# First full version of the sequence-mixer plus product-key FFN block in raw Bass: five engine programs with hand-placed semaphores

A Trainium2 kernel in raw Bass, reviewed for correctness before it was run.

## The reference

~~~python
import numpy as np
import jax
import jax.numpy as jnp
def _softmax(x, axis=-1):
    return jax.nn.softmax(x, axis=axis)
def _gelu(x):
    return jax.nn.gelu(x, approximate=True)
def _silu(x):
    return jax.nn.silu(x)
def _sigmoid(x):
    return jax.nn.sigmoid(x)
def _layernorm(x, axis=-1, eps=1e-05):
    m = jnp.mean(x, axis=axis, keepdims=True)
    v = jnp.var(x, axis=axis, keepdims=True)
    return (x - m) / jnp.sqrt(v + eps)
def _scatter_add(tgt, idx, src, axis=0):
    return tgt.at[idx].add(src)
def _segment_sum(src, seg, n):
    return jax.ops.segment_sum(src, seg, n)
kernel_name = 'mk_seq_postln_d1_jaxref_r8_af33ec'
def setup_inputs(seed: int=0):
    np.random.seed(seed)
    _w = jnp.asarray
    def _L0_attn_setup():
        import jax, jax.numpy as jnp
        import numpy as np
        B, S, D = (4, 512, 128)
        key = jax.random.key(seed)
        ks = jax.random.split(key, 7)
        scale = 1.0 / np.sqrt(D)
        return {'x': jax.random.normal(ks[0], (B, S, D), dtype=jnp.float32), 'W_in': jax.random.normal(ks[1], (D, D), dtype=jnp.float32) * scale, 'W_select': jax.random.normal(ks[2], (D, D), dtype=jnp.float32) * scale, 'W_gate': jax.random.normal(ks[3], (D, D), dtype=jnp.float32) * scale, 'W_out': jax.random.normal(ks[4], (D, D), dtype=jnp.float32) * scale, 'W_delta': jax.random.normal(ks[5], (D, D), dtype=jnp.float32) * scale, 'log_a': jax.random.normal(ks[6], (D,), dtype=jnp.float32) * 0.1}
    _L0_attn_in = _L0_attn_setup()
    def _L0_ffn_setup():
        import jax, jax.numpy as jnp
        import numpy as np
        TOPK = 8
        BN_EPS = 1e-05
        key = jax.random.key(seed)
        ks = jax.random.split(key, 5)
        b, n, d = (2, 128, 128)
        h, nk, kd = (8, 32, 128)
        ne = nk * nk
        scale = 0.02
        return {'inputs': jax.random.normal(ks[0], (b, n, d), jnp.float32), 'gamma': jnp.ones((d,), jnp.float32), 'beta': jnp.zeros((d,), jnp.float32), 'w_q': jax.random.normal(ks[1], (2 * h * kd, d), jnp.float32) * scale, 'keys': jax.random.normal(ks[2], (h, nk, 2, kd), jnp.float32) * scale, 'key_in': jax.random.normal(ks[3], (ne, d), jnp.float32) * scale, 'key_out': jax.random.normal(ks[4], (ne, d), jnp.float32) * scale}
    _L0_ffn_in = _L0_ffn_setup()
    _d = {'L0_attn_x': _L0_attn_in['x'], 'L0_attn_W_in': _L0_attn_in['W_in'], 'L0_attn_W_select': _L0_attn_in['W_select'], 'L0_attn_W_gate': _L0_attn_in['W_gate'], 'L0_attn_W_out': _L0_attn_in['W_out'], 'L0_attn_W_delta': _L0_attn_in['W_delta'], 'L0_attn_log_a': _L0_attn_in['log_a'], 'L0_ffn_gamma': _L0_ffn_in['gamma'], 'L0_ffn_beta': _L0_ffn_in['beta'], 'L0_ffn_w_q': _L0_ffn_in['w_q'], 'L0_ffn_keys': _L0_ffn_in['keys'], 'L0_ffn_key_in': _L0_ffn_in['key_in'], 'L0_ffn_key_out': _L0_ffn_in['key_out']}
    _x0 = _d['L0_attn_x']
    _d['L0_attn_x'] = jax.random.normal(jax.random.fold_in(jax.random.key(seed), 1), (4, 1024, 128), dtype=_x0.dtype)
    del _x0
    return _d
def reference(L0_attn_x, L0_attn_W_in, L0_attn_W_select, L0_attn_W_gate, L0_attn_W_out, L0_attn_W_delta, L0_attn_log_a, L0_ffn_gamma, L0_ffn_beta, L0_ffn_w_q, L0_ffn_keys, L0_ffn_key_in, L0_ffn_key_out):
    def _L0_attn_ref(x, W_in, W_select, W_gate, W_out, W_delta, log_a):
        import jax, jax.numpy as jnp
        import numpy as np
        B, S, D = (4, 512, 128)
        a_base = jax.nn.sigmoid(log_a).astype(x.dtype)
        delta = jnp.maximum(jax.nn.softplus(jnp.einsum('bsd,ed->bse', x, W_delta)), 0.0001)
        decay = jnp.exp(-delta * a_base)
        update = jax.nn.sigmoid(jnp.einsum('bsd,ed->bse', x, W_select)) * jnp.tanh(jnp.einsum('bsd,ed->bse', x, W_in))
        gate = jax.nn.sigmoid(jnp.einsum('bsd,ed->bse', x, W_gate))
        def step(state, inputs):
            dec_t, upd_t = inputs
            state = dec_t * state + upd_t
            return (state, state)
        init = jnp.zeros((x.shape[0], x.shape[2]), dtype=x.dtype)
        _, states = jax.lax.scan(step, init, (decay.transpose(1, 0, 2), update.transpose(1, 0, 2)))
        states = states.transpose(1, 0, 2)
        out = gate * states
        y = jnp.einsum('bsd,ed->bse', out, W_out)
        return y
    def _L0_ffn_ref(inputs, gamma, beta, w_q, keys, key_in, key_out):
        import jax, jax.numpy as jnp
        import numpy as np
        TOPK = 8
        BN_EPS = 1e-05
        b, n, d = inputs.shape
        h, nk, _, kd = keys.shape
        k = TOPK
        x = inputs.reshape(b * n, d)
        mu = jnp.mean(x, axis=0)
        var = jnp.mean(jnp.square(x - mu), axis=0)
        xn = (x - mu) * jax.lax.rsqrt(var + BN_EPS) * gamma + beta
        q = (xn @ w_q.T).reshape(b, n, 2, h, kd).transpose(2, 0, 1, 3, 4)
        sim = jnp.einsum('pbnhd,hkpd->pbnhk', q, keys)
        s, i = jax.lax.top_k(sim, k)
        sx, sy = (s[0], s[1])
        ix, iy = (i[0], i[1])
        all_scores = (sx[..., :, None] + sy[..., None, :]).reshape(b, n, h, k * k)
        all_idx = (ix[..., :, None] * nk + iy[..., None, :]).reshape(b, n, h, k * k)
        scores, pk = jax.lax.top_k(all_scores, k)
        idx = jnp.take_along_axis(all_idx, pk, axis=-1)
        w_down = key_in[idx]
        w_up = key_out[idx]
        o = jnp.einsum('bnd,bnhkd->bnhk', inputs, w_down)
        o = jax.nn.gelu(o, approximate=False) * jax.nn.softmax(scores, axis=-1)
        return jnp.einsum('bnhk,bnhkd->bnd', o, w_up)
    x = L0_attn_x
    x = _layernorm(x + _L0_attn_ref(x, L0_attn_W_in, L0_attn_W_select, L0_attn_W_gate, L0_attn_W_out, L0_attn_W_delta, L0_attn_log_a), axis=-1)
    x = _layernorm(x + _L0_ffn_ref(x, L0_ffn_gamma, L0_ffn_beta, L0_ffn_w_q, L0_ffn_keys, L0_ffn_key_in, L0_ffn_key_out), axis=-1)
    return x
_drawn_inputs = setup_inputs
def setup_inputs(seed=0):
    import zlib
    import numpy as np
    out = dict(_drawn_inputs(seed))
    spreads = {'L0_ffn_gamma': (1.0, 0.6), 'L0_ffn_beta': (0.0, 0.8)}
    factors = {'L0_attn_log_a': 7.388,
     'L0_ffn_w_q': 8.0,
     'L0_ffn_keys': 8.0,
     'L0_ffn_key_in': 8.0,
     'L0_ffn_key_out': 8.0}
    for name, (base, spread) in spreads.items():
        noise = np.random.default_rng([zlib.crc32(name.encode()), seed]).standard_normal(out[name].shape)
        drawn = base * np.exp(spread * noise) if base else spread * noise
        out[name] = jnp.asarray(drawn.astype(out[name].dtype))
    for name, factor in factors.items():
        out[name] = (out[name] * factor).astype(out[name].dtype)
    return out
~~~

## The kernel

A first version; none has passed the check yet.

The kernel runs the gated recurrent mixer, a layernorm, batch-normalised product-key top-8 routing, the expert FFN and a final layernorm in one launch. The recurrence uses the vector scan on transposed activations. Query and key weights are folded into one score matrix, and the top 8 of 64 pairs come from 20 sufficient candidates whose expert code is packed above the halves of the exponentials. One-hot fp16 matmuls scatter the softmax weights into a dense expert-by-token matrix, so the expert lookup becomes dense matmuls. Every engine is software-pipelined over chunks of four token tiles, ordered by monotone semaphores.

~~~python
from contextlib import ExitStack
import concourse.bass as bass
from concourse import mybir
ALU = mybir.AluOpType
ACT = mybir.ActivationFunctionType
AX_X = mybir.AxisListType.X
F32 = mybir.dt.float32
F16 = mybir.dt.float16
U16 = mybir.dt.uint16
U32 = mybir.dt.uint32
I32 = mybir.dt.int32
P = 128
LN_EPS = 1e-5
BN_EPS = 1e-5
W_SCALE = 2.0 ** 14
REPLACED = -3.0e38
CODE_BASE = 128
def seqffn_kernel(nc, x, w_in, w_select, w_gate, w_out, w_delta, log_a, gamma, beta, w_q, keys,
                  key_in, key_out, out):
    B, S, D = x.shape
    H, NK, _, KD = keys.shape
    NE = NK * NK
    TOPK = 8
    T = B * S // P
    CH = 4
    CW = CH * P
    NCH = T // CH
    HALVES = S // CW
    ROWS = 2 * H
    NCAND = 20
    SL = H * TOPK
    JL, JH = 4, NK // 4
    assert D == P and KD == P and NK == 32 and H == 8 and NE == JH * P
    x_v = x.rearrange("b (n p) d -> p (b n) d", p=P)
    out_v = out.rearrange("b (n p) d -> p (b n) d", p=P)
    with ExitStack() as ctx:
        def sb(name, shape, dt=F32):
            return ctx.enter_context(nc.sbuf_tensor(name, shape, dt))
        def sem(name):
            return ctx.enter_context(nc.semaphore(name))
        psum = ctx.enter_context(nc.psum_tensor("psum", [P, 8 * 512], F32))
        def bank(i):
            return psum[:, i * 512:(i + 1) * 512]
        ident = sb("ident", [P, P])
        ident16 = sb("ident16", [P, P], F16)
        iota_i = sb("iota_i", [P, 2, NK, 2], I32)
        iota = sb("iota", [P, 2, NK, 2], F16)
        eps = sb("eps", [P, 1])
        cols = sb("cols", [P, 3])
        a_base = sb("a_base", [P, 1])
        neg_a = sb("neg_a", [P, 1])
        nat = sb("nat", [P, 17, P])
        trn = sb("trn", [P, 17, P])
        wq = sb("wq", [P, ROWS, P])
        ko = sb("ko", [P, JH, P])
        msim = sb("msim", [P, ROWS * NK])
        xs = sb("xs", [P, 2, CH, P])
        shared = sb("shared", [P, 9, 2, CW])
        xT, absd, lnd, sp, decay, tin, sel, gate, states = (shared[:, i] for i in range(9))
        st1 = sb("st1", [P, T, 6])
        mv1 = sb("mv1", [P, T, 2])
        rstd1 = sb("rstd1", [P, T])
        x1 = sb("x1", [P, T, P])
        x1T = sb("x1T", [P, (T + 2) * P])
        bst = sb("bst", [P, NCH, 6])
        bmv = sb("bmv", [P, 2])
        bsd = sb("bsd", [P, 1])
        bsc = sb("bsc", [P, 2])
        xn = sb("xn", [P, 2, P])
        sims = sb("sims", [P, 2, ROWS, NK])
        vals = sb("vals", [P, ROWS, TOPK])
        idx = sb("idx", [P, ROWS, TOPK], U32)
        ixf = sb("ixf", [P, H, TOPK])
        cand = sb("cand", [P, H, NCAND])
        code = sb("code", [P, H, NCAND])
        top = sb("top", [P, H, TOPK])
        dif = sb("dif", [P, H, NCAND])
        ex = sb("ex", [P, H * NCAND])
        marked = sb("marked", [P, H, NCAND])
        words = sb("words", [P, 2, H, NCAND])
        picked = sb("picked", [P, 2, H, TOPK])
        exk = sb("exk", [P, H, TOPK])
        zsum = sb("zsum", [P, H])
        zinv = sb("zinv", [P, H])
        wk = sb("wk", [P, H, TOPK])
        codes = sb("codes", [P, 2, SL], U16)
        lists = sb("lists", [P, 4, 2, SL], F16)
        listsT = sb("listsT", [P, 4, P], F16)
        hotx = sb("hotx", [P, 2, P // 2, NK, 2], F16)
        hoty = sb("hoty", [P, P // 2, NK, 2], F16)
        hotw = sb("hotw", [P, 2, 2, P // 2, NK, 2], F16)
        pev = shared[:, 0:4].rearrange("p a b w -> p (a b w)").rearrange("p (j t) -> p j t", j=NK)
        pt = sb("pt", [P, JH, CW])
        gl = shared[:, 4:8].rearrange("p a b w -> p (a b) w")
        zf = sb("zf", [P, CH, P])
        st2 = sb("st2", [P, CH, 6])
        mv2 = sb("mv2", [P, CH, 2])
        rstd2 = sb("rstd2", [P, CH])
        outb = sb("outb", [P, CH, P])
        words16 = words[:, :, :, :].rearrange("p w h c -> p w (h c)").bitcast(U16).rearrange(
            "p w (c s) -> p w c s", s=2)
        picked16 = picked[:, :, :, :].rearrange("p w h k -> p w (h k)").bitcast(U16).rearrange(
            "p w (k s) -> p w k s", s=2)
        ex16 = ex[:, :].bitcast(U16).rearrange("p (c s) -> p s c", s=2)
        exk16 = exk[:, :, :].rearrange("p h k -> p (h k)").bitcast(U16).rearrange(
            "p (k s) -> p s k", s=2)
        b_xT, b_delta, b_in, b_sel, b_gate, b_y1 = (bank(i) for i in range(6))
        b_w = (bank(6), bank(7))
        b_sim, b_g, b_y2 = bank(4), bank(5), bank(6)
        b_lists = bank(7)[:, 0:256].bitcast(F16)
        names = """ld_w ld_keys ld_rest ld_x0 ld_x1 c_ident c_iota c_misc
            w_trn w_evac m_mm m_evac c_cols c_nega
            xT_mm xT_evac z_delta z_in z_sel z_gate ln_done sp_raw sp_done decay_done tin_done
            sel_done gate_done upd_done scan_done gated y1_mm x1_sum st1_done mv1_done sd1 rstd1_done
            nrm x1T_mm x1T_evac bst_done x1_copy bmv_done bsd_done bsd_inv bsc_half bsc_mu bsc_done
            xn_done sim_mm sims_ready vals_done idx_done ixf_done cand_done top_done dif_done ex_done
            lo_done code_done marked_done hi_done picked_done exk_done codes_done z_done zinv_done
            wk_done whi_done wlo_done conv_done lists_mm lists_evac hoty_done hot_done hotlo_done
            p_mm p_evac relaid g_mm gelu_done a_done y2_mm zf_done st2_done mv2_done sd2 rstd2_done
            out_done stored""".split()
        s = {n: sem(n) for n in names}
        class Sems:
            pass
        block = ctx.enter_context(nc.Block())
        def wait(eng, name, value):
            if isinstance(value, int) and value <= 0:
                return
            eng.wait_ge(s[name], value)
        def hold(eng, name, value):
            if not isinstance(value, int):
                value = eng.snap(value)
                eng.wait_ge(s[name], 1)
            wait(eng, name, value)
        @block.sync
        def _(sp_eng):
            for n, w in enumerate((w_delta, w_in, w_select, w_gate, w_out)):
                sp_eng.dma_start(nat[:, n, :], w).then_inc(s["ld_w"], 16)
            with sp_eng.Fori(0, B) as b:
                for k in range(HALVES):
                    if True:
                        sp_eng.wait_ge(s["x1_sum"], b * 2 + 0)
                        sp_eng.wait_ge(s["xT_mm"], b * 2 + 0)
                    sp_eng.dma_start(xs[:, k, :, :], x_v[:, bass.ds(b * (2 * CH) + k * CH, CH), :]).then_inc(
                        s[f"ld_x{k}"], 16)
            def relayout(q):
                hold(sp_eng, "p_evac", q * 4 + 4)
                wait(sp_eng, "a_done", q * JH)
                for c in range(4):
                    for jl in range(JL):
                        sp_eng.dma_start(pt[32 * jl:32 * jl + 32, :, c * P:(c + 1) * P],
                                         pev[32 * c:32 * c + 32, jl * JH:(jl + 1) * JH, :]).then_inc(s["relaid"], 16)
            def store(q):
                wait(sp_eng, "out_done", q + 1)
                sp_eng.dma_start(out_v[:, bass.ds(q * CH, CH), :], outb[:, :, :]).then_inc(s["stored"], 16)
            relayout(0)
            with sp_eng.Fori(2, NCH) as q:
                store(q - 2)
                relayout(q - 1)
            store(NCH - 2)
            relayout(NCH - 1)
            store(NCH - 1)
            sp_eng.wait_ge(s["stored"], 16 * NCH)
        @block.gpsimd
        def _(pool):
            pool.memset(ident[:, :], 0.0)
            pool.memset(ident16[:, :], 0.0)
            pool.memset(eps[:, :], LN_EPS)
            pool.memset(x1T[:, T * P:(T + 2) * P], 0.0).then_inc(s["c_misc"], 1)
            pool.wait_ge(s["c_misc"], 1)
            for m in (ident, ident16):
                pool.affine_select(out=m[:, :], in_=m[:, :], compare_op=ALU.not_equal, fill=1.0, base=0,
                                   pattern=[[-1, P]], channel_multiplier=1).then_inc(s["c_ident"], 1)
            pool.iota(iota_i[:, 0], pattern=[[NK, NK], [0, 2]], base=0, channel_multiplier=0)
            pool.iota(iota_i[:, 1], pattern=[[1, NK], [0, 2]], base=0, channel_multiplier=0).then_inc(s["c_iota"], 1)
            with pool.Fori(0, NCH // 2) as b:
                for k in range(2):
                    pool.wait_ge(s["nrm"], b * 2 + (k + 1))
                    pool.tensor_copy(x1[:, bass.ds(b * (2 * CH) + k * CH, CH), :], xs[:, k, :, :]).then_inc(s["x1_copy"], 1)
            with pool.Fori(0, T // 4) as q:
                for par in range(2):
                    for hf in range(2):
                        g = slice(32 * hf, 32 * hf + 32)
                        pool.wait_ge(s["hoty_done"], q * 4 + (par * 2 + hf + 1))
                        if hf == 0:
                            pool.wait_ge(s["p_mm"], q * 2 + par - 1) if par else pool.wait_ge(s["p_mm"], q * 2 + 0)
                        w_lo = listsT[:, 3, 64 * hf:64 * hf + 64].rearrange("p (g s) -> p g s", s=2)
                        pool.tensor_tensor(
                            hotw[:, par, 1, g, :, :], hoty[:, g, :, :],
                            w_lo.unsqueeze(2).to_broadcast([P, 32, NK, 2]), ALU.mult).then_inc(s["hotlo_done"], 1)
        @block.scalar
        def _(act):
            act.dma_start(cols[:, 0:1], log_a.rearrange("(d o) -> d o", o=1)).then_inc(s["ld_rest"], 16)
            act.dma_start(cols[:, 1:2], gamma.rearrange("(d o) -> d o", o=1)).then_inc(s["ld_rest"], 16)
            act.dma_start(cols[:, 2:3], beta.rearrange("(d o) -> d o", o=1)).then_inc(s["ld_rest"], 16)
            for g in range(2):
                act.dma_start(nat[:, 5 + 2 * g:7 + 2 * g, :],
                              keys[4 * g:4 * g + 4].rearrange("h k p d -> (h k) p d")).then_inc(s["ld_keys"], 16)
            for jl in range(JL):
                for dst, src in ((nat[32 * jl:32 * jl + 32, 9:17, :], key_in), (ko[32 * jl:32 * jl + 32, :, :], key_out)):
                    act.dma_start(dst, src.rearrange("(i l h) d -> l i h d", l=JL, h=JH)[jl]).then_inc(s["ld_keys"], 16)
            act.dma_start(wq[:, :, :], w_q.rearrange("(r k) d -> k r d", k=P)).then_inc(s["ld_keys"], 16)
            def weights_out(g):
                n = min(4, 17 - 4 * g)
                act.wait_ge(s["w_trn"], g + 1)
                act.activation(trn[:, 4 * g:4 * g + n, :], b_w[g % 2][:, 0:n * P], ACT.Copy).then_inc(s["w_evac"], 1)
            act.wait_ge(s["ld_rest"], 48)
            act.activation(a_base[:, :], cols[:, 0:1], ACT.Sigmoid).then_inc(s["c_cols"], 1)
            act.wait_ge(s["c_cols"], 1)
            act.mul(neg_a[:, :], a_base[:, :], -1.0).then_inc(s["c_nega"], 1)
            weights_out(0)
            weights_out(1)
            act.wait_ge(s["c_nega"], 1)
            with act.Fori(0, B) as b:
                for k in range(2):
                    act.wait_ge(s["z_delta"], b * 2 + (k + 1))
                    act.wait_ge(s["sp_raw"], b * 2 + 0)
                    act.activation(absd[:, k], b_delta, ACT.Abs).then_inc(s["decay_done"], 1)
                    act.wait_ge(s["decay_done"], b * 8 + (3 * k + 1))
                    act.activation(sp[:, k], absd[:, k], ACT.Exp, scale=-1.0).then_inc(s["decay_done"], 1)
                    act.wait_ge(s["decay_done"], b * 8 + (3 * k + 2))
                    act.activation(lnd[:, k], sp[:, k], ACT.Ln, bias=1.0).then_inc(s["decay_done"], 1)
                    act.wait_ge(s["decay_done"], b * 8 + (3 * k + 3))
                    act.nop().then_inc(s["ln_done"], 1)
                for k in range(2):
                    act.wait_ge(s["sp_done"], b * 2 + (k + 1))
                    act.wait_ge(s["scan_done"], b * 2 + 0)
                    act.activation(decay[:, k], sp[:, k], ACT.Exp, scale=neg_a[:, 0:1]).then_inc(s["decay_done"], 1)
                for k in range(2):
                    act.wait_ge(s["gated"], b * 2 + 0)
                    act.wait_ge(s["z_in"], b * 2 + (k + 1))
                    act.activation(tin[:, k], b_in, ACT.Tanh).then_inc(s["tin_done"], 1)
                    act.wait_ge(s["z_sel"], b * 2 + (k + 1))
                    act.activation(sel[:, k], b_sel, ACT.Sigmoid).then_inc(s["sel_done"], 1)
                    act.wait_ge(s["z_gate"], b * 2 + (k + 1))
                    act.activation(gate[:, k], b_gate, ACT.Sigmoid).then_inc(s["gate_done"], 1)
            for g in range(2, 5):
                weights_out(g)
            act.wait_ge(s["m_mm"], 1)
            act.activation(msim[:, :], b_w[1], ACT.Copy).then_inc(s["m_evac"], 1)
            act.wait_ge(s["mv1_done"], 6)
            act.wait_ge(s["c_misc"], 1)
            act.activation(rstd1[:, :], mv1[:, :, 1], ACT.Sqrt, bias=eps[:, 0:1]).then_inc(s["sd1"], 1)
            with act.Fori(0, NCH // 2) as b:
                for k in range(2):
                    act.wait_ge(s["x1T_mm"], b * 2 + (k + 1))
                    act.activation(x1T[:, bass.ds(b * (2 * CW) + k * CW, CW)], b_in if k else b_delta,
                                   ACT.Copy).then_inc(s["x1T_evac"], 1)
            act.wait_ge(s["bmv_done"], 1)
            act.activation(bsd[:, :], bmv[:, 1:2], ACT.Sqrt, bias=eps[:, 0:1]).then_inc(s["bsd_done"], 1)
            act.wait_ge(s["bsc_done"], 1)
            act.wait_ge(s["x1T_evac"], NCH)
            def normed(n, par):
                wait(act, "sim_mm", n - 1)
                act.activation(xn[:, par], x1T[:, bass.ds(n * P, P)], ACT.Identity,
                               bias=bsc[:, 1:2], scale=bsc[:, 0:1]).then_inc(s["xn_done"], 1)
            def sims_out(n, par):
                wait(act, "sim_mm", n + 1)
                wait(act, "idx_done", n - 1)
                act.activation(sims[:, par].rearrange("p r k -> p (r k)"), b_sim, ACT.Copy).then_inc(s["sims_ready"], 1)
            def exps(n, par):
                wait(act, "dif_done", n + 1)
                wait(act, "lo_done", n)
                act.activation(ex[:, :], dif[:, :, :].rearrange("p h c -> p (h c)"), ACT.Exp).then_inc(s["ex_done"], 1)
                wait(act, "ex_done", n + 1)
                wait(act, "picked_done", n)
                act.activation(words16[:, :, :, 0], ex16, ACT.Copy).then_inc(s["lo_done"], 1)
            def convert(n, par, m):
                wait(act, "codes_done", n + 1)
                wait(act, "lists_mm", m)
                act.activation(lists[:, 0:2, par, :], codes[:, :, :], ACT.Copy).then_inc(s["conv_done"], 1)
            def lists_out(m):
                wait(act, "lists_mm", m + 1)
                wait(act, "hot_done", m * 2)
                wait(act, "hotlo_done", m * 2)
                act.activation(listsT[:, :, :].rearrange("p f t -> p (f t)"), b_lists, ACT.Copy).then_inc(s["lists_evac"], 1)
            def p_out(q, t):
                wait(act, "p_mm", q * 2 + (t // 2 + 1))
                wait(act, "relaid", q * 256)
                src = psum[:, 1024 * (t % 2):1024 * (t % 2) + 1024].rearrange("p (g j) -> p j g", g=32)
                act.activation(pev[:, :, 32 * t:32 * t + 32], src, ACT.Copy, scale=1.0 / W_SCALE).then_inc(s["p_evac"], 1)
            def gelus(q):
                for jh in range(JH):
                    wait(act, "g_mm", q * JH + (jh + 1))
                    wait(act, "y2_mm", q)
                    act.activation(gl[:, jh], b_g, ACT.Gelu).then_inc(s["gelu_done"], 1)
            def spread2(q):
                wait(act, "mv2_done", q + 1)
                wait(act, "out_done", q)
                act.activation(rstd2[:, :], mv2[:, :, 1], ACT.Sqrt, bias=eps[:, 0:1]).then_inc(s["sd2"], 1)
            def quad(q, pair_before, quad_before):
                for t in range(4):
                    n, par = q * 4 + t, t % 2
                    exps(n, par)
                    sims_out(n + 1, 1 - par)
                    normed(n + 2, par)
                    convert(n, par, q * 2 + t // 2)
                    if t == 0 and quad_before:
                        spread2(q - 2)
                    if t == 2:
                        lists_out(q * 2)
                        if pair_before:
                            p_out(q - 1, 2)
                            p_out(q - 1, 3)
                            gelus(q - 1)
                p_out(q, 0)
                p_out(q, 1)
                lists_out(q * 2 + 1)
            normed(0, 0)
            normed(1, 1)
            sims_out(0, 0)
            quad(0, False, False)
            quad(1, True, False)
            with act.Fori(2, NCH) as q:
                quad(q, True, True)
            spread2(NCH - 2)
            p_out(NCH - 1, 2)
            p_out(NCH - 1, 3)
            gelus(NCH - 1)
            spread2(NCH - 1)
        @block.vector
        def _(dve):
            dve.wait_ge(s["c_iota"], 1)
            dve.tensor_copy(iota[:, :, :, :], iota_i[:, :, :, :]).then_inc(s["c_cols"], 1)
            with dve.Fori(0, B) as b:
                for k in range(2):
                    dve.wait_ge(s["xT_mm"], b * 2 + (k + 1))
                    dve.wait_ge(s["z_gate"], b * 2 + 0)
                    dve.tensor_copy(xT[:, k], b_xT).then_inc(s["xT_evac"], 1)
                for k in range(2):
                    dve.wait_ge(s["ln_done"], b * 2 + (k + 1))
                    dve.scalar_tensor_tensor(out=absd[:, k], in0=b_delta, scalar=0.0, in1=lnd[:, k],
                                             op0=ALU.max, op1=ALU.add).then_inc(s["sp_raw"], 1)
                    dve.wait_ge(s["sp_raw"], b * 2 + (k + 1))
                    dve.tensor_scalar(sp[:, k], absd[:, k], 1e-4, None, ALU.max).then_inc(s["sp_done"], 1)
                for k in range(2):
                    dve.wait_ge(s["tin_done"], b * 2 + (k + 1))
                    dve.wait_ge(s["sel_done"], b * 2 + (k + 1))
                    dve.tensor_tensor(tin[:, k], tin[:, k], sel[:, k], ALU.mult).then_inc(s["upd_done"], 1)
                    dve.wait_ge(s["upd_done"], b * 2 + (k + 1))
                    dve.wait_ge(s["decay_done"], b * 8 + (7 + k))
                    dve.tensor_tensor_scan(states[:, k], decay[:, k], tin[:, k],
                                           0.0 if k == 0 else states[:, 0, CW - 1:CW],
                                           ALU.mult, ALU.add).then_inc(s["scan_done"], 1)
                    dve.wait_ge(s["scan_done"], b * 2 + (k + 1))
                    dve.wait_ge(s["gate_done"], b * 2 + (k + 1))
                    dve.wait_ge(s["y1_mm"], b * 2 + 0)
                    dve.tensor_tensor(sel[:, k], states[:, k], gate[:, k], ALU.mult).then_inc(s["gated"], 1)
                for k in range(2):
                    dve.wait_ge(s["y1_mm"], b * 2 + (k + 1))
                    at = b * (2 * CH) + k * CH
                    dve.tensor_tensor(x1[:, bass.ds(at, CH), :], b_y1.rearrange("p (t d) -> p t d", t=CH), xs[:, k],
                                      ALU.add).then_inc(s["x1_sum"], 1)
                    dve.wait_ge(s["x1_sum"], b * 2 + (k + 1))
                    for t in range(CH):
                        dve.bn_stats(st1[:, bass.ds(at + t, 1), :], x1[:, bass.ds(at + t, 1), :]).then_inc(s["st1_done"], 1)
            dve.wait_ge(s["st1_done"], T)
            dve.tensor_tensor(mv1[:, :, 0], st1[:, :, 1], st1[:, :, 4], ALU.add).then_inc(s["mv1_done"], 1)
            dve.tensor_tensor(mv1[:, :, 1], st1[:, :, 1], st1[:, :, 4], ALU.subtract).then_inc(s["mv1_done"], 1)
            dve.tensor_tensor(rstd1[:, :], st1[:, :, 2], st1[:, :, 5], ALU.add).then_inc(s["mv1_done"], 1)
            dve.wait_ge(s["mv1_done"], 3)
            dve.tensor_scalar(mv1[:, :, 0], mv1[:, :, 0], 0.5, None, ALU.mult).then_inc(s["mv1_done"], 1)
            dve.scalar_tensor_tensor(out=mv1[:, :, 1], in0=mv1[:, :, 1], scalar=0.25, in1=mv1[:, :, 1],
                                     op0=ALU.mult, op1=ALU.mult).then_inc(s["mv1_done"], 1)
            dve.wait_ge(s["mv1_done"], 5)
            dve.scalar_tensor_tensor(out=mv1[:, :, 1], in0=rstd1[:, :], scalar=1.0 / D, in1=mv1[:, :, 1],
                                     op0=ALU.mult, op1=ALU.add).then_inc(s["mv1_done"], 1)
            dve.wait_ge(s["sd1"], 1)
            dve.reciprocal(rstd1[:, :], rstd1[:, :]).then_inc(s["rstd1_done"], 1)
            dve.wait_ge(s["rstd1_done"], 1)
            with dve.Fori(0, NCH // 2) as b:
                for k in range(2):
                    dve.wait_ge(s["x1T_mm"], b * 2 + 0)
                    dve.wait_ge(s["x1_copy"], b * 2 + 0)
                    for t in range(CH):
                        n = b * (2 * CH) + (k * CH + t)
                        last = dve.tensor_scalar(xs[:, k, t:t + 1, :], x1[:, bass.ds(n, 1), :], mv1[:, bass.ds(n, 1), 0],
                                                 rstd1[:, bass.ds(n, 1)], ALU.subtract, ALU.mult)
                    last.then_inc(s["nrm"], 1)
                for k in range(2):
                    dve.wait_ge(s["x1T_mm"], b * 2 + (k + 1))
                    dve.bn_stats(bst[:, bass.ds(b * 2 + k, 1), :], b_in if k else b_delta).then_inc(s["bst_done"], 1)
            dve.wait_ge(s["bst_done"], NCH)
            dve.bn_aggr(bmv[:, :], bst[:, :, :]).then_inc(s["bmv_done"], 1)
            dve.wait_ge(s["bsd_done"], 1)
            dve.reciprocal(bsd[:, :], bsd[:, :]).then_inc(s["bsd_inv"], 1)
            dve.wait_ge(s["bsd_inv"], 1)
            dve.tensor_tensor(bsc[:, 0:1], bsd[:, :], cols[:, 1:2], ALU.mult).then_inc(s["bsc_half"], 1)
            dve.wait_ge(s["bsc_half"], 1)
            dve.tensor_tensor(bsd[:, :], bsc[:, 0:1], bmv[:, 0:1], ALU.mult).then_inc(s["bsc_mu"], 1)
            dve.wait_ge(s["bsc_mu"], 1)
            dve.tensor_tensor(bsc[:, 1:2], cols[:, 2:3], bsd[:, :], ALU.subtract).then_inc(s["bsc_done"], 1)
            def select(n, par, m):
                sim = sims[:, par]
                hold(dve, "sims_ready", n + 1)
                for r in range(ROWS):
                    last = dve.max(vals[:, r, :], sim[:, r, :])
                last.then_inc(s["vals_done"], 1)
                hold(dve, "vals_done", n + 1)
                for r in range(ROWS):
                    last = dve.max_index(idx[:, r, :], vals[:, r, :], sim[:, r, :])
                last.then_inc(s["idx_done"], 1)
                vx, vy = vals[:, 0:H, :], vals[:, H:ROWS, :]
                dve.tensor_tensor(cand[:, :, 0:8], vx[:, :, 0:1].to_broadcast([P, H, 8]), vy[:, :, :], ALU.add)
                dve.tensor_tensor(cand[:, :, 8:12], vx[:, :, 1:2].to_broadcast([P, H, 4]), vy[:, :, 0:4], ALU.add)
                dve.tensor_tensor(cand[:, :, 12:16].rearrange("p h (a b) -> p h a b", a=2),
                                  vx[:, :, 2:4].unsqueeze(3).to_broadcast([P, H, 2, 2]),
                                  vy[:, :, 0:2].unsqueeze(2).to_broadcast([P, H, 2, 2]), ALU.add)
                dve.tensor_tensor(cand[:, :, 16:20], vx[:, :, 4:8], vy[:, :, 0:1].to_broadcast([P, H, 4]),
                                  ALU.add).then_inc(s["cand_done"], 1)
                wait(dve, "idx_done", n + 1)
                iy = idx[:, H:ROWS, :]
                dve.tensor_scalar(ixf[:, :, :], idx[:, 0:H, :], float(CODE_BASE), None, ALU.add).then_inc(s["ixf_done"], 1)
                hold(dve, "cand_done", n + 1)
                for h in range(H):
                    last = dve.max(top[:, h, :], cand[:, h, :])
                last.then_inc(s["top_done"], 1)
                wait(dve, "ixf_done", n + 1)
                for lo, hi, a, yb in ((0, 8, 0, iy), (8, 12, 1, iy[:, :, 0:4]), (12, 14, 2, iy[:, :, 0:2]),
                                      (14, 16, 3, iy[:, :, 0:2])):
                    dve.scalar_tensor_tensor(out=code[:, :, lo:hi], in0=ixf[:, :, a:a + 1].to_broadcast([P, H, hi - lo]),
                                             scalar=float(NK), in1=yb, op0=ALU.mult, op1=ALU.add)
                dve.scalar_tensor_tensor(out=code[:, :, 16:20], in0=ixf[:, :, 4:8], scalar=float(NK),
                                         in1=iy[:, :, 0:1].to_broadcast([P, H, 4]), op0=ALU.mult,
                                         op1=ALU.add).then_inc(s["code_done"], 1)
                wait(dve, "ex_done", n)
                wait(dve, "top_done", n + 1)
                dve.tensor_tensor(dif[:, :, :], cand[:, :, :], top[:, :, 0:1].to_broadcast([P, H, NCAND]),
                                  ALU.subtract).then_inc(s["dif_done"], 1)
                for h in range(H):
                    last = dve.match_replace(marked[:, h, :], top[:, h, :], cand[:, h, :], REPLACED)
                last.then_inc(s["marked_done"], 1)
                wait(dve, "code_done", n + 1)
                wait(dve, "marked_done", n + 1)
                for w in range(2):
                    last = dve.scalar_tensor_tensor(
                        out=words16[:, w, :, 1],
                        in0=marked[:, :, :].rearrange("p h c -> p (h c)"), scalar=REPLACED / 2,
                        in1=code[:, :, :].rearrange("p h c -> p (h c)"),
                        op0=ALU.is_lt, op1=ALU.mult)
                last.then_inc(s["hi_done"], 1)
                hold(dve, "hi_done", n + 1)
                wait(dve, "lo_done", n + 1)
                for w in range(2):
                    for h in range(H):
                        last = dve.max(picked[:, w, h, :], words[:, w, h, :])
                last.then_inc(s["picked_done"], 1)
                wait(dve, "conv_done", n)
                wait(dve, "picked_done", n + 1)
                dve.tensor_copy(exk16, picked16[:, :, :, 0]).then_inc(s["exk_done"], 1)
                dve.tensor_scalar(codes[:, 0, :], picked16[:, 0, :, 1], NK * (NK - 1), None, ALU.bitwise_and)
                dve.tensor_scalar(codes[:, 1, :], picked16[:, 0, :, 1], NK - 1, None,
                                  ALU.bitwise_and).then_inc(s["codes_done"], 1)
                wait(dve, "exk_done", n + 1)
                dve.reduce_sum(zsum[:, :], exk[:, :, :], AX_X).then_inc(s["z_done"], 1)
                wait(dve, "z_done", n + 1)
                dve.reciprocal(zinv[:, :], zsum[:, :]).then_inc(s["zinv_done"], 1)
                wait(dve, "zinv_done", n + 1)
                dve.scalar_tensor_tensor(out=wk[:, :, :], in0=exk[:, :, :], scalar=W_SCALE,
                                         in1=zinv[:, :].unsqueeze(2).to_broadcast([P, H, TOPK]), op0=ALU.mult,
                                         op1=ALU.mult).then_inc(s["wk_done"], 1)
                wait(dve, "lists_mm", m)
                wait(dve, "wk_done", n + 1)
                flat = wk[:, :, :].rearrange("p h k -> p (h k)")
                dve.tensor_copy(lists[:, 2, par, :], flat).then_inc(s["whi_done"], 1)
                wait(dve, "whi_done", n + 1)
                dve.tensor_tensor(lists[:, 3, par, :], flat, lists[:, 2, par, :], ALU.subtract).then_inc(s["wlo_done"], 1)
            def one_hots(m, par):
                wait(dve, "lists_evac", m + 1)
                wait(dve, "p_mm", m - 1)
                for hf in range(2):
                    g = slice(32 * hf, 32 * hf + 32)
                    def spread(f):
                        v = listsT[:, f, 64 * hf:64 * hf + 64].rearrange("p (g s) -> p g s", s=2)
                        return v.unsqueeze(2).to_broadcast([P, 32, NK, 2])
                    wait(dve, "hotlo_done", m * 2 - 1 + hf)
                    dve.tensor_tensor(hoty[:, g], iota[:, 1].unsqueeze(1).to_broadcast([P, 32, NK, 2]), spread(1),
                                      ALU.is_equal).then_inc(s["hoty_done"], 1)
                    dve.tensor_tensor(hotx[:, par, g], iota[:, 0].unsqueeze(1).to_broadcast([P, 32, NK, 2]), spread(0),
                                      ALU.is_equal)
                    wait(dve, "hoty_done", m * 2 + (hf + 1))
                    dve.tensor_tensor(hotw[:, par, 0, g], hoty[:, g], spread(2), ALU.mult).then_inc(s["hot_done"], 1)
            def weigh(q):
                wait(dve, "relaid", q * 256 + 256)
                for jh in range(JH):
                    wait(dve, "gelu_done", q * JH + (jh + 1))
                    by_token = gl[:, jh].rearrange("p (t c g) -> p t c g", t=CH, c=4)
                    dve.tensor_tensor(by_token, pt[:, jh].rearrange("p (c t g) -> p t c g", c=4, t=CH), by_token,
                                      ALU.mult).then_inc(s["a_done"], 1)
            def residual(q):
                wait(dve, "y2_mm", q + 1)
                dve.tensor_tensor(zf[:, :, :], b_y2.rearrange("p (t d) -> p t d", t=CH), x1[:, bass.ds(q * CH, CH), :],
                                  ALU.add).then_inc(s["zf_done"], 1)
                wait(dve, "zf_done", q + 1)
                for t in range(CH):
                    last = dve.bn_stats(st2[:, t, :], zf[:, t, :])
                last.then_inc(s["st2_done"], 1)
                hold(dve, "st2_done", q + 1)
                for t in range(CH):
                    last = dve.bn_aggr(mv2[:, t, :], st2[:, t, :])
                last.then_inc(s["mv2_done"], 1)
            def norm_out(q):
                wait(dve, "sd2", q + 1)
                dve.reciprocal(rstd2[:, :], rstd2[:, :]).then_inc(s["rstd2_done"], 1)
                wait(dve, "rstd2_done", q + 1)
                wait(dve, "stored", q * 16)
                for t in range(CH):
                    last = dve.tensor_scalar(outb[:, t, :], zf[:, t, :], mv2[:, t, 0:1], rstd2[:, t:t + 1],
                                             ALU.subtract, ALU.mult)
                last.then_inc(s["out_done"], 1)
            def quad(q, pair_before, quad_before):
                select(q * 4, 0, q * 2)
                if quad_before:
                    residual(q - 2)
                if pair_before:
                    one_hots(q * 2 - 1, 1)
                select(q * 4 + 1, 1, q * 2)
                if quad_before:
                    norm_out(q - 2)
                select(q * 4 + 2, 0, q * 2 + 1)
                one_hots(q * 2, 0)
                select(q * 4 + 3, 1, q * 2 + 1)
                if pair_before:
                    weigh(q - 1)
            quad(0, False, False)
            quad(1, True, False)
            with dve.Fori(2, NCH) as q:
                quad(q, True, True)
            residual(NCH - 2)
            one_hots(T // 2 - 1, 1)
            norm_out(NCH - 2)
            weigh(NCH - 1)
            residual(NCH - 1)
            norm_out(NCH - 1)
        @block.tensor
        def _(pe):
            def weights(g):
                if g >= 2:
                    pe.wait_ge(s["w_evac"], g - 1)
                for n in range(4 * g, min(4 * g + 4, 17)):
                    last = pe.transpose(b_w[g % 2][:, (n % 4) * P:(n % 4 + 1) * P], nat[:, n, :], ident[:, :])
                last.then_inc(s["w_trn"], 1)
            pe.wait_ge(s["c_ident"], 2)
            pe.wait_ge(s["ld_w"], 80)
            weights(0)
            pe.wait_ge(s["ld_keys"], 16 * 11)
            weights(1)
            pe.wait_ge(s["w_evac"], 2)
            with pe.Fori(0, B) as b:
                for k in range(2):
                    pe.wait_ge(s[f"ld_x{k}"], b * 16 + 16)
                    pe.wait_ge(s["xT_evac"], b * 2 + k)
                    for t in range(CH):
                        last = pe.transpose(b_xT[:, t * P:(t + 1) * P], xs[:, k, t, :], ident[:, :])
                    last.then_inc(s["xT_mm"], 1)
                    pe.wait_ge(s["xT_evac"], b * 2 + (k + 1))
                    for n, (to, done, used) in enumerate(((b_delta, "z_delta", "sp_raw"), (b_in, "z_in", "tin_done"),
                                                          (b_sel, "z_sel", "sel_done"), (b_gate, "z_gate", "gate_done"))):
                        pe.wait_ge(s[used], b * 2 + k)
                        pe.matmul(to, trn[:, n, :], xT[:, k], start=True, stop=True).then_inc(s[done], 1)
                for k in range(2):
                    pe.wait_ge(s["gated"], b * 2 + (k + 1))
                    pe.wait_ge(s["x1_sum"], b * 2 + k)
                    for t in range(CH):
                        last = pe.matmul(b_y1[:, t * P:(t + 1) * P], sel[:, k, t * P:(t + 1) * P], trn[:, 4, :],
                                         start=True, stop=True)
                    last.then_inc(s["y1_mm"], 1)
            for g in range(2, 5):
                weights(g)
            pe.wait_ge(s["w_evac"], 5)
            for r in range(ROWS):
                p, h = r // H, r % H
                last = pe.matmul(b_w[1][:, r * NK:(r + 1) * NK], wq[:, r, :],
                                 trn[:, 5 + 2 * (h // 4) + p, (h % 4) * NK:(h % 4 + 1) * NK], start=True, stop=True)
            last.then_inc(s["m_mm"], 1)
            with pe.Fori(0, NCH // 2) as b:
                for k in range(2):
                    pe.wait_ge(s["nrm"], b * 2 + (k + 1))
                    pe.wait_ge(s["x1T_evac"], b * 2 + 0)
                    pe.wait_ge(s["bst_done"], b * 2 + 0)
                    to = b_in if k else b_delta
                    for t in range(CH):
                        last = pe.transpose(to[:, t * P:(t + 1) * P], xs[:, k, t, :], ident[:, :])
                    last.then_inc(s["x1T_mm"], 1)
            pe.wait_ge(s["m_evac"], 1)
            pe.wait_ge(s["x1T_evac"], NCH)
            def scores(n, par):
                wait(pe, "xn_done", n + 1)
                wait(pe, "sims_ready", n)
                pe.matmul(b_sim, xn[:, par], msim[:, :], start=True, stop=True).then_inc(s["sim_mm"], 1)
            def lists_turned(m):
                wait(pe, "conv_done", m * 2 + 2)
                wait(pe, "wlo_done", m * 2 + 2)
                wait(pe, "lists_evac", m)
                for f in range(4):
                    last = pe.transpose(b_lists[:, f * P:(f + 1) * P],
                                        lists[:, f, :, :].rearrange("p t s -> p (t s)"), ident16[:, :])
                last.then_inc(s["lists_mm"], 1)
            def scatter(m, par):
                hold(pe, "p_evac", m * 2)
                for hf in range(2):
                    hold(pe, "hotlo_done", m * 2 + (hf + 1))
                    wait(pe, "hot_done", m * 2 + (hf + 1))
                    for g in range(32):
                        for c in (2 * hf, 2 * hf + 1):
                            tok = 32 * c + g
                            for tile in range(2):
                                rows = slice(64 * tile, 64 * tile + 64)
                                at = 1024 * tile + NK * g
                                for part in range(2):
                                    last = pe.matmul(psum[32 * c:32 * c + 32, at:at + NK],
                                                     hotx[rows, par, tok // 2, :, tok % 2],
                                                     hotw[rows, par, part, tok // 2, :, tok % 2],
                                                     start=(part == 0), stop=(part == 1))
                last.then_inc(s["p_mm"], 1)
            def experts_in(q):
                for jh in range(JH):
                    wait(pe, "gelu_done", q * JH + jh)
                    pe.matmul(b_g, trn[:, 9 + jh, :],
                              x1T[:, bass.ds(q * CW, CW)], start=True, stop=True).then_inc(s["g_mm"], 1)
            def experts_out(q):
                wait(pe, "a_done", q * JH + JH)
                wait(pe, "zf_done", q)
                for t in range(CH):
                    for jh in range(JH):
                        last = pe.matmul(b_y2[:, t * P:(t + 1) * P],
                                         gl[:, jh, t * P:(t + 1) * P], ko[:, jh, :], start=(jh == 0), stop=(jh == JH - 1))
                last.then_inc(s["y2_mm"], 1)
            def quad(q, pair_before):
                scores(q * 4 + 1, 1)
                scores(q * 4 + 2, 0)
                if pair_before:
                    scatter(q * 2 - 1, 1)
                lists_turned(q * 2)
                scores(q * 4 + 3, 1)
                scores(q * 4 + 4, 0)
                if pair_before:
                    experts_in(q - 1)
                scatter(q * 2, 0)
                lists_turned(q * 2 + 1)
                if pair_before:
                    experts_out(q - 1)
            scores(0, 0)
            quad(0, False)
            with pe.Fori(1, NCH) as q:
                quad(q, True)
            scatter(T // 2 - 1, 1)
            experts_in(NCH - 1)
            experts_out(NCH - 1)
_INS = ['L0_attn_x', 'L0_attn_W_in', 'L0_attn_W_select', 'L0_attn_W_gate', 'L0_attn_W_out', 'L0_attn_W_delta',
        'L0_attn_log_a', 'L0_ffn_gamma', 'L0_ffn_beta', 'L0_ffn_w_q', 'L0_ffn_keys', 'L0_ffn_key_in',
        'L0_ffn_key_out']
def kernel(**inputs):
    import numpy as _np
    import concourse.bacc as _bacc
    from concourse import mybir as _mybir
    from concourse.bass_utils import run_bass_kernel_spmd as _run
    nc = _bacc.Bacc("TRN2", target_bir_lowering=False, num_devices=1)
    arrays, args = {}, []
    for name in _INS:
        a = _np.ascontiguousarray(inputs[name])
        arrays[f"in_{name}_dram"] = a
        args.append(nc.dram_tensor(f"in_{name}_dram", a.shape, _mybir.dt.from_np(a.dtype), kind="ExternalInput").ap())
    shape = inputs['L0_attn_x'].shape
    args.append(nc.dram_tensor("out_0_dram", shape, _mybir.dt.float32, kind="ExternalOutput").ap())
    seqffn_kernel(nc, *args)
    r = _run(nc, [arrays], core_ids=[0])
    return r.results[0]["out_0_dram"]
~~~

## The check

The check is the build for the chip, then a run in the instruction-level simulator with its race detector on. The run must end, and the outputs must be finite and agree with the reference within bounds. The ways it can end:

A. it passes
B. a data race: two accesses to the same memory (SBUF, PSUM or DRAM) that nothing orders, a PSUM bank conflict among them
C. a semaphore race: a wait that different increments can meet, or an increment or clear that is not ordered with a wait and can change what the wait sees
D. deadlock or hang: instructions wait on each other for ever, whether the build finds the cycle, the simulator stops, or the run times out
E. NaN or inf turns up in an output or on the way
F. wrong values: finite, but they differ from the reference by more than the check allows
G. a read of memory that was never written or still holds another tile's data, or an access out of bounds
H. the build refuses the kernel: no space, an operand or instruction that the hardware rules do not allow, or a check of the builder such as low-precision accumulation
I. the chip stops the program with an error

## The review, before the run

**Space.** The SBUF tensors add up to about 202,000 bytes per partition, against roughly 208 KiB usable. PSUM is exactly eight banks, and there are 89 semaphores. Nothing overflows.

**Setup.** `ld_w` 80, `ld_rest` 48 and `ld_keys` 16*11 each match their full DMA counts. `ident` and `eps` are covered by `c_ident` and `c_misc`.

The doubtful place is `c_cols`:
- ScalarE does `act.activation(a_base[:, :], cols[:, 0:1], ACT.Sigmoid).then_inc(s["c_cols"], 1)`, then `act.wait_ge(s["c_cols"], 1)`, then the `neg_a` multiply.
- VectorE also does `dve.tensor_copy(iota[:, :, :, :], ...).then_inc(s["c_cols"], 1)`.
- The total is 2 and the wait asks for 1, so either increment can satisfy it.
- VectorE depends only on a few short Pool instructions. ScalarE first waits for three DMAs, at about 2 µs each by the Trainium skill's DMA page, and needs an activation table. The iota copy probably arrives first.
- The multiply may then start while the sigmoid is still writing `a_base`. Elsewhere on ScalarE and VectorE the code separates dependent instructions of one engine with a wait; here that wait proves nothing.
- It is the only semaphore that two engines increment.

**Recurrence loop.**
- `decay_done` rises 8 per trip (3+3+2), matching `b * 8 + (7 + k)`.
- The delta bank is read by ScalarE, then by VectorE after `ln_done`, and is rewritten after `sp_raw`.
- `sel` is rewritten after `z_sel`, which follows the previous trip's `y1_mm` in PE order.
- `xs` reloads wait for `x1_sum` and `xT_mm`.

No cycle found.

**First layernorm.** Combining the even and odd statistics is algebraically right. `mv1_done` reaches 3, 5 and 6 as waited.

**Transposing x1.** ScalarE copies `b_in if k else b_delta` after `x1T_mm`. VectorE runs `bn_stats` on the same bank after the same wait. Nothing orders these two reads. The Trainium skill's PSUM page says two engines reading one bank and quadrant at once also collide. This is the second suspect and comes later in the run.

**Top-k.**
- The candidate split 8+4+2+2+4=20 covers all pairs with (i+1)(j+1) ≤ 8.
- Codes span 4096 to 5119, so packed words are normal positive floats; unselected ones are subnormal or zero and sort last.
- Masks 992 and 31 recover the x and y codes, exact in fp16.
- ScalarE's low halves and VectorE's high halves of `words` are disjoint bytes; both are awaited before `max`.

**Scatter.**
- `hoty` reuse waits `hotlo_done` at m*2-1+hf; `hotx` and `hotw` wait `p_mm` at m-1.
- Pool's par=0 wait on 2q is stricter than needed, but scatter 2q-1 precedes the lists it depends on.
- Row tiles 0 and 64 write separate bank pairs. Each start/stop pair is adjacent, so no partial sum is cleared.
- `pev` and `pt` reuse is covered by `relaid` (16 DMAs, 256 per chunk) and `a_done`.
- Expert order i*32+l*8+h agrees in `key_in`, `key_out` and `pt`.

**Pipeline ends.** Scores run to tile 32 and `normed` to 33; `x1T` has two zeroed padding tiles. `p_evac` 30 allows the last scatter. The final two stores follow `out_done`. Walking quads 0, 1, a general q and the tail finds no circular wait.

**Numerics.** Gelu is the exact form, and the fp16 high/low weight split loses almost nothing. Routing ties could move an isolated token.

**Least trust:** the `c_cols` wait. It stands at the very start, and two unordered engines can meet it.

Chances: A 10%, B 26%, C 49%, D 2%, E 2%, F 4%, G 1%, H 5%, I 1%.

Forecast: C

## The result

The version failed with a semaphore race.

~~~text
SemaphoreRace: Activation (I-264) waits for semaphore $112 c_cols >= 1, which can be met by DVE (I-759) (incremented it to 1) and also by Activation (I-262) (incremented it to 2): on hardware the wait may pass after either.
~~~

## The repair

A later version passed the same check. Against the failing version:

~~~diff
--- before.py
+++ after.py
@@ -108,7 +108,7 @@
         b_w = (bank(6), bank(7))
         b_sim, b_g, b_y2 = bank(4), bank(5), bank(6)
         b_lists = bank(7)[:, 0:256].bitcast(F16)
-        names = """ld_w ld_keys ld_rest ld_x0 ld_x1 c_ident c_iota c_misc
+        names = """passed iota_done ld_w ld_keys ld_rest ld_x0 ld_x1 c_ident c_iota c_misc
             w_trn w_evac m_mm m_evac c_cols c_nega
             xT_mm xT_evac z_delta z_in z_sel z_gate ln_done sp_raw sp_done decay_done tin_done
             sel_done gate_done upd_done scan_done gated y1_mm x1_sum st1_done mv1_done sd1 rstd1_done
@@ -127,10 +127,9 @@
                 return
             eng.wait_ge(s[name], value)
         def hold(eng, name, value):
+            wait(eng, name, value)
             if not isinstance(value, int):
-                value = eng.snap(value)
-                eng.wait_ge(s[name], 1)
-            wait(eng, name, value)
+                eng.sem_inc(s["passed"], 1)
         @block.sync
         def _(sp_eng):
             for n, w in enumerate((w_delta, w_in, w_select, w_gate, w_out)):
@@ -320,7 +319,7 @@
         @block.vector
         def _(dve):
             dve.wait_ge(s["c_iota"], 1)
-            dve.tensor_copy(iota[:, :, :, :], iota_i[:, :, :, :]).then_inc(s["c_cols"], 1)
+            dve.tensor_copy(iota[:, :, :, :], iota_i[:, :, :, :]).then_inc(s["iota_done"], 1)
             with dve.Fori(0, B) as b:
                 for k in range(2):
                     dve.wait_ge(s["xT_mm"], b * 2 + (k + 1))
@@ -377,7 +376,7 @@
                                                  rstd1[:, bass.ds(n, 1)], ALU.subtract, ALU.mult)
                     last.then_inc(s["nrm"], 1)
                 for k in range(2):
-                    dve.wait_ge(s["x1T_mm"], b * 2 + (k + 1))
+                    dve.wait_ge(s["x1T_evac"], b * 2 + (k + 1))
                     dve.bn_stats(bst[:, bass.ds(b * 2 + k, 1), :], b_in if k else b_delta).then_inc(s["bst_done"], 1)
             dve.wait_ge(s["bst_done"], NCH)
             dve.bn_aggr(bmv[:, :], bst[:, :, :]).then_inc(s["bmv_done"], 1)
@@ -438,8 +437,8 @@
                         in1=code[:, :, :].rearrange("p h c -> p (h c)"),
                         op0=ALU.is_lt, op1=ALU.mult)
                 last.then_inc(s["hi_done"], 1)
+                wait(dve, "lo_done", n + 1)
                 hold(dve, "hi_done", n + 1)
-                wait(dve, "lo_done", n + 1)
                 for w in range(2):
                     for h in range(H):
                         last = dve.max(picked[:, w, h, :], words[:, w, h, :])
@@ -465,6 +464,8 @@
                 wait(dve, "whi_done", n + 1)
                 dve.tensor_tensor(lists[:, 3, par, :], flat, lists[:, 2, par, :], ALU.subtract).then_inc(s["wlo_done"], 1)
             def one_hots(m, par):
+                if isinstance(m, int):
+                    wait(dve, "iota_done", 1)
                 wait(dve, "lists_evac", m + 1)
                 wait(dve, "p_mm", m - 1)
                 for hf in range(2):
@@ -598,8 +599,8 @@
             def scatter(m, par):
                 hold(pe, "p_evac", m * 2)
                 for hf in range(2):
+                    wait(pe, "hot_done", m * 2 + (hf + 1))
                     hold(pe, "hotlo_done", m * 2 + (hf + 1))
-                    wait(pe, "hot_done", m * 2 + (hf + 1))
                     for g in range(32):
                         for c in (2 * hf, 2 * hf + 1):
                             tok = 32 * c + g
~~~

## Which parts matter

Each of these was run through the same check:

- the repair without its part at lines 130 to 133 (from `if not isinstance(value, int):`) of the failing version: passed the check
- the repair without its part at lines 441 to 442 (from `hold(dve, "hi_done", n + 1)`) of the failing version: passed the check
- the repair without its part at lines 468 to 602 (from `wait(dve, "lists_evac", m + 1)`) of the failing version: passed the check
- the repair without its part at lines 380 to 380 (from `dve.wait_ge(s["x1T_mm"], b * 2 + (k + 1))`) of the failing version: failed with a data race ("PsumBankConflict: PSUM bank conflict (core 0): DVE READ(psum) and the earlier Activation READ(psum) both use PSUM bank 1, partitions 0-31, and nothing orders them: the earlier instruction is Activation instruction #80 and engine DVE is only synchronized with Activation instructions through #79. Two engines may not access one 2048-byte PSUM bank within the same 32-partition quadrant at the same time, reads included and whether or not their bytes overlap (here partitions 0-127 on Activation and 0-127 on DVE): the bank is one single-ported RAM per partition")
- only the part of the repair at lines 111 to 111 (from `names = """ld_w ld_keys ld_rest ld_x0 ld_x1 c_ident c_iota c_misc`) of the failing version: failed with a semaphore race, as before
- only the part of the repair at lines 380 to 380 (from `dve.wait_ge(s["x1T_mm"], b * 2 + (k + 1))`) of the failing version: failed with a semaphore race, as before

## Why

**The fault.** Semaphore `c_cols` has two increments, on two engines that nothing orders at that point, and one wait that asks for only one of them.

- ScalarE: `act.activation(a_base[:, :], cols[:, 0:1], ACT.Sigmoid).then_inc(s["c_cols"], 1)`, then `act.wait_ge(s["c_cols"], 1)`, then `act.mul(neg_a[:, :], a_base[:, :], -1.0)`.
- VectorE: `dve.tensor_copy(iota[:, :, :, :], iota_i[:, :, :, :]).then_inc(s["c_cols"], 1)`.

The wait should tell ScalarE that its sigmoid has finished writing `a_base`. VectorE's copy waits only for `c_iota`, which the Pool engine raises after its two iotas. ScalarE's sigmoid first waits for `ld_rest` to reach 48, which is three DMAs. Neither chain waits for the other.

**The message.** In the run the copy (I-759) came first and raised `c_cols` from 0 to 1. The sigmoid (I-262) raised it to 2. The wait (I-264) asks for at least 1, so the copy alone meets it while the sigmoid may still be in flight. The checker reports that two different increments can satisfy the wait, and that on hardware it may pass after either.

**What removes it.** Two lines act together. The `names` line declares `iota_done`, and the VectorE copy now increments `iota_done`. `c_cols` then has the sigmoid's increment alone, and reaching 1 means exactly what the multiply needs. This cures the ordering; it does not merely quiet the checker. The `names` line by itself was run and failed as before, which is expected because a declared but unused semaphore changes nothing. The two lines together, without the rest, were not run.

**A second, separate fault.** The `bn_stats` over the transposed x1 waited on `x1T_mm`. ScalarE's copy of the same bank, `b_in if k else b_delta`, waits on the same signal. Both engines may therefore read one bank at once. The repair without line 380 failed with a PSUM bank conflict on bank 1, which is `b_delta`. Waiting on `x1T_evac` puts VectorE's read after ScalarE's copy. Line 380 alone still gave the semaphore race, so it does not cure the first failure, yet the rest of the repair does not pass without it.

**What is not needed.** Each of these parts was left out singly and the check still passed:

- the rewritten `hold` at lines 130 to 133;
- the swapped waits on `hi_done` and `lo_done` at lines 441 to 442;
- the part at lines 468 to 602, which covers the `iota_done` wait in `one_hots` and the swapped waits in `scatter`.

**What is not settled.** No run dropped all three of these parts together. The smallest repair the evidence points to is the `names` line, the copy's new semaphore and line 380 (not run). Raising ScalarE's wait to 2 would also force both increments to have happened (not run). The output does not show whether the multiply read a stale `a_base` in the simulator.

## On a chip

It could do harm: if VectorE's increment comes first, the multiply may read `a_base` before the sigmoid's result has landed, and a wrong `neg_a` would make the decays computed from it wrong. The tool message says the wait may pass after either increment on hardware, and the Trainium skill's VectorE page reports stale reads between consecutive instructions of one engine with no semaphore, among them a ScalarE accumulator output used as the next op's `scale`. That page does not measure a plain ScalarE output read by the next ScalarE instruction.

## The review in hindsight

The forecast of C was right, and it named the exact pair. The deciding step was counting increments against the wait: "The total is 2 and the wait asks for 1, so either increment can satisfy it." It then compared what each engine waits for beforehand and predicted that the iota copy would come first. The message confirms this, with DVE raising the semaphore to 1 and Activation to 2.

The review's second suspect was also real. It said of the `bn_stats` and the ScalarE copy that "Nothing orders these two reads" and placed them later in the run. The repair without line 380 failed on that bank conflict. No real flaw shows.

## What to carry to other kernels

For each semaphore, list every instruction that increments it, across all engine programs, and ask whether any wait asks for fewer than the total while the increments come from engines that nothing orders. If so, the wait may not prove which event happened; giving each event its own semaphore is one cure. Separately, when two engines read the same 32-partition quadrant of one PSUM bank after the same matmul or transpose signal, make one wait for the other's completion, because reads against reads also conflict.
